# A change to a kernel

A Trainium2 kernel in raw Bass. Each change is traced through the code before it is run; then its result is given, and at the end why.

## The inputs

From the reference program:

~~~python
kernel_name = 'mk_seq_postln_d2_jaxref_r4_6f1f05'
~~~

The reference program's inputs, by name, type and shape:

~~~text
L0_attn_x: float32 [1, 2048, 512]
L0_attn_Wq: float32 [512, 512]
L0_attn_Wk: float32 [512, 512]
L0_attn_Wv: float32 [512, 512]
L0_attn_Wo: float32 [512, 512]
L0_attn_lq1: float32 [16]
L0_attn_lk1: float32 [16]
L0_attn_lq2: float32 [16]
L0_attn_lk2: float32 [16]
L0_ffn_G: float32 [512, 8]
L0_ffn_gate_w: float32 [8, 64, 512]
L0_ffn_up_w: float32 [8, 64, 512]
L0_ffn_down_w: float32 [8, 512, 64]
L0_ffn_lora_A: float32 [8, 16, 512]
L0_ffn_lora_B: float32 [8, 512, 16]
L1_attn_W_in: float32 [8512, 512]
L1_attn_conv_w: float32 [4352, 1, 4]
L1_attn_conv_b: float32 [4352]
L1_attn_dt_bias: float32 [64]
L1_attn_A_log: float32 [64]
L1_attn_D_param: float32 [64]
L1_attn_norm_w: float32 [4096]
L1_attn_W_out: float32 [512, 4096]
L1_ffn_w_gate: int8 [512, 2048]
L1_ffn_w_up: int8 [512, 2048]
L1_ffn_w_down: int8 [2048, 512]
L1_ffn_s_gate: float32 [2048]
L1_ffn_s_up: float32 [2048]
L1_ffn_s_down: float32 [512]
~~~

## The kernel

This version passes the check below. Parts that the changes do not touch are left out, as marked.

~~~python
import math
from contextlib import ExitStack
import concourse.bass as bass
from concourse import mybir
F32 = mybir.dt.float32
F32R = mybir.dt.float32r
BF16 = mybir.dt.bfloat16
ALU = mybir.AluOpType
ACT = mybir.ActivationFunctionType
AX = mybir.AxisListType
ds = bass.ds
P = 128
T = 2048
E = 512
TT = T // P
EK = E // P
CHUNK = 512
NCH = T // CHUNK
LN_EPS = 1e-5
NEG = -3.0e38
HD = 16
PAIRS = 16
VD = 2 * HD
LAMBDA_INIT = 0.8 - 0.6 * math.exp(-0.3 * 12)
def constants(nc, g):
    made = g.sem("constants_made")
    with nc.Block() as block:
        @block.gpsimd
        def _(pool):
# ... lines 30 to 42 stand in the diff
    pe.matmul(out, lh, rl, start=False, stop=False)
    return pe.matmul(out, lh, rh, start=False, stop=stop)
def qkv(nc, g, xT, Wq, Wk, Wv, QD, KD):
    with ExitStack() as ctx:
        sb = lambda name, shape, dt=F32: ctx.enter_context(nc.sbuf_tensor(name, shape, dt))
# ... lines 48 to 50 left out
        xraw = sb("xraw", [P, 2, T])
        NS = 4
        sh = sb("qk_high", [P, NS, CHUNK], F32R)
        sl = sb("qk_low", [P, NS, CHUNK], F32R)
        ps = [ctx.enter_context(nc.psum_tensor(f"qkv_ps{i}", [P, CHUNK], F32)) for i in range(8)]
# ... lines 56 to 59 left out
        prod, high, low = g.sem("qk_prod"), g.sem("qk_high"), g.sem("qk_low")
        out = [g.sem(f"qk_out{i}") for i in range(NS)]
        v_prod, v_done = g.sem("v_prod"), g.sem("v_done")
        outs = [(w, m, c) for c in range(NCH) for w in range(2) for m in range(EK)]
        with nc.Block() as block:
            @block.sync
            def _(sp):
# ... lines 67 to 74 left out
                for n, (w, m, c) in enumerate(outs):
                    sp.wait_ge(low, n + 1)
                    for part, s in enumerate((sh, sl)):
# ... lines 78 to 101 left out
            def _(dve):
                for w in range(3):
                    dve.wait_ge(w_high, w + 1)
                    dve.tensor_tensor(wl[w][:, :, :], wraw[w][:, :, :], wh[w][:, :, :].bitcast(F32),
                                      ALU.subtract).then_inc(w_low, 1)
                    if w < 2:
                        for k in range(2 * w, 2 * w + 2):
                            dve.wait_ge(x_high, k + 1)
                            dve.tensor_tensor(g.xl[:, k, :], xraw[:, k % 2, :], g.xh[:, k, :].bitcast(F32),
                                              ALU.subtract).then_inc(x_low, 1)
                for n, (w, m, c) in enumerate(outs):
                    dve.wait_ge(high, n + 1)
                    dve.scalar_tensor_tensor(out=sl[:, n % NS, :], in0=ps[n % 8][:, :], scalar=(HD ** -0.5, 1.0)[w],
                                             in1=sh[:, n % NS, :].bitcast(F32), op0=ALU.mult,
                                             op1=ALU.subtract).then_inc(low, 1)
            @block.tensor
            def _(pe):
                pe.wait_ge(w_low, 2)
                pe.wait_ge(x_low, EK)
                for n, (w, m, c) in enumerate(outs):
                    if n >= 8:
                        pe.wait_ge(low, n - 7)
                    for k in range(EK):
                        mm = product3(pe, ps[n % 8][:, :],
                                      (wh[w][:, k, m * P:(m + 1) * P], wl[w][:, k, m * P:(m + 1) * P]),
                                      (g.xh[:, k, c * CHUNK:(c + 1) * CHUNK], g.xl[:, k, c * CHUNK:(c + 1) * CHUNK]),
# ... lines 128 to 130 left out
                for i in range(TT):
                    if i < 8:
                        pe.wait_ge(low, len(outs) - 7 + i)
                    else:
                        pe.wait_ge(v_done, i - 7)
                    for k in range(EK):
                        mm = product3(pe, ps[i % 8][:, :],
                                      (g.xh[:, k, i * P:(i + 1) * P], g.xl[:, k, i * P:(i + 1) * P]),
                                      (wh[2][:, k, :], wl[2][:, k, :]), start=(k == 0), stop=(k == EK - 1))
# ... lines 140 to 299 stand in the diff
                dve.wait_ge(lam, 2)
                for n in range(2):
                    dve.tensor_reduce(le[:, n:n + 1], lp[:, n, :], AX.X, ALU.add).then_inc(lam_sum, 1)
                dve.wait_ge(lam_exp, 1)
                dve.tensor_tensor(le[:, 0:1], le[:, 3:4], le[:, 2:3], ALU.subtract).then_inc(lam, 1)
# ... lines 305 to 349 stand in the diff
    w_high, w_low = g.sem(f"sw_{what}_high"), g.sem(f"sw_{what}_low")
    with nc.Block() as block:
        @block.sync
        def _(sp):
            for n, (src, raw, hi, lo) in enumerate(items):
                if n >= 2:
                    sp.wait_ge(w_low, n - 1)
                sp.dma_start(raw, src).then_inc(w_in[n % 2], 16)
        @block.scalar
        def _(act):
            for n, (src, raw, hi, lo) in enumerate(items):
                act.wait_ge(w_in[n % 2], 16 * (n // 2 + 1))
                act.activation(hi, raw, ACT.Copy).then_inc(w_high, 1)
        @block.vector
        def _(dve):
            for n, (src, raw, hi, lo) in enumerate(items):
                dve.wait_ge(w_high, n + 1)
                dve.tensor_tensor(lo, raw, hi.bitcast(F32), ALU.subtract).then_inc(w_low, 1)
def rms_norm(nc, g, A):
    with ExitStack() as ctx:
        sb = lambda name, shape, dt=F32: ctx.enter_context(nc.sbuf_tensor(name, shape, dt))
# ... lines 371 to 374 left out
        with nc.Block() as block:
            @block.scalar
            def _(act):
                for i in range(TT):
                    if i >= 2:
                        act.wait_ge(summed, i - 1)
                    act.activation(sq[:, i % 2, :], A[:, i, :], ACT.Square).then_inc(squared, 1)
                act.wait_ge(biased, 1)
                act.activation(ms[:, :, :], ms[:, :, :], ACT.Sqrt).then_inc(rooted, 1)
# ... lines 384 to 398 left out
def turn(nc, g, X, xh, xl, mv=None):
    tag = g.tag()
    with ExitStack() as ctx:
        rstd = ctx.enter_context(nc.sbuf_tensor(f"rstd{tag}", [P, TT], F32))
        tp = [ctx.enter_context(nc.psum_tensor(f"turn{tag}_{b}", [P, EK, P], F32)) for b in range(LOADB)]
        eps, root, inv, normed = (g.sem(f"{n}{tag}") for n in ("ln_eps", "ln_root", "ln_inv", "ln_normed"))
        turned, high, low = (g.sem(f"{n}{tag}") for n in ("turned", "turn_high", "turn_low"))
        with nc.Block() as block:
            @block.scalar
            def _(act):
                if mv is not None:
                    act.wait_ge(eps, 1)
                    act.activation(rstd[:, :], rstd[:, :], ACT.Sqrt).then_inc(root, 1)
                for i in range(TT):
                    act.wait_ge(turned, i + 1)
                    act.activation(xh[:, :, i * P:(i + 1) * P], tp[i % LOADB][:, :, :], ACT.Copy).then_inc(high, 1)
# ... lines 415 to 451 left out
            def _(sp):
                for i in range(TT):
                    if i >= NB:
                        sp.wait_ge(added, i - NB + 1)
                    sp.dma_start(xin[:, i % NB, :], x_dram[i * P:(i + 1) * P, :]).then_inc(x_in[i % NB], 16)
            @block.tensor
            def _(pe):
                for i in range(TT):
                    if i >= NB:
                        pe.wait_ge(added, i - NB + 1)
                    for k in range(EK):
                        mm = product3(pe, ps[i % NB][:, :], (ah[:, k, i * P:(i + 1) * P], al[:, k, i * P:(i + 1) * P]),
                                      (wh[:, k, :], wl[:, k, :]), start=(k == 0), stop=(k == EK - 1))
                    mm.then_inc(done, 1)
# ... lines 466 to 475 left out
EX = 8
# ... lines 477 to 479 left out
def moe(nc, g, X, xh, xl, W, mv):
    AR = EX * RANK + EX
    with ExitStack() as ctx:
        sb = lambda name, shape, dt=F32: ctx.enter_context(nc.sbuf_tensor(name, shape, dt))
# ... lines 484 to 491 left out
        with ExitStack() as inner:
            ps = [inner.enter_context(nc.psum_tensor(f"moe_ar{b}", [P, AR], F32)) for b in range(4)]
            made, prod, read_l, read_r = g.sem("moe_made"), g.sem("moe_prod"), g.sem("moe_read_l"), g.sem("moe_read_r")
            step, exped = g.sem("moe_step"), g.sem("moe_exped")
            with nc.Block() as block:
                @block.gpsimd
                def _(pool):
                    pool.memset(lower[:, :, :], 1.0).then_inc(made, 1)
                    pool.wait_ge(made, 1)
                    pool.affine_select(out=lower[:, :, :], in_=lower[:, :, :], compare_op=ALU.is_gt, fill=0.0, base=0,
                                       pattern=[[1, EX], [-1, EX]], channel_multiplier=0).then_inc(made, 1)
                @block.tensor
                def _(pe):
                    for i in range(TT):
                        if i >= 4:
                            pe.wait_ge(read_r, i - 3)
                        for k in range(EK):
                            mm = product3(pe, ps[i % 4][:, :], (xh[:, k, i * P:(i + 1) * P], xl[:, k, i * P:(i + 1) * P]),
                                          (W["first"][0][:, k, :], W["first"][1][:, k, :]), start=(k == 0), stop=(k == EK - 1))
                        mm.then_inc(prod, 1)
                @block.scalar
                def _(act):
                    for i in range(TT):
                        act.wait_ge(prod, i + 1)
                        act.activation(lr[:, i, :], ps[i % 4][:, 0:EX * RANK], ACT.Copy).then_inc(read_l, 1)
                    act.wait_ge(step, 2)
                    act.activation(ex[:, :, :], ex[:, :, :], ACT.Exp).then_inc(exped, 1)
# ... lines 519 to 557 left out
        pb = lambda n, s: ctx.enter_context(nc.psum_tensor(n, s, F32))
# ... lines 559 to 561 left out
        turned, high, low, down = g.sem("moe_turned"), g.sem("moe_high"), g.sem("moe_low"), g.sem("moe_down")
# ... lines 563 to 644 left out
    return tuple(ctx.enter_context(nc.sbuf_tensor(f"{name}_{s}", shape, F32R)) for s in ("high", "low"))
NH = 64
# ... lines 647 to 649 left out
TAPS = 4
CL = P
XO, BO, DTO = DI, 2 * DI, 2 * DI + 2 * NS
GH = 4
GROUPS = NH // GH
# ... lines 655 to 660 left out
def scan_inputs(nc, g, xh, xl, W, ch, dt_bias, A_log, D):
    with ExitStack() as ctx:
        sb = lambda name, shape, dt=F32: ctx.enter_context(nc.sbuf_tensor(name, shape, dt))
# ... lines 664 to 667 left out
        bias = sb("si_bias", [P, NH])
# ... lines 669 to 677 left out
                def _(sp):
                    sp.dma_start(bias[:, :], dt_bias.partition_broadcast(P)).then_inc(vec_in, 16)
                    sp.dma_start(eA[:, :], A_log.partition_broadcast(P)).then_inc(vec_in, 16)
# ... lines 681 to 732 left out
        step, exped = g.sem("si_step"), g.sem("si_exped")
# ... lines 734 to 736 left out
            def _(act):
                act.wait_ge(step, 2)
                act.activation(u, u, ACT.Exp, scale=-1.0).then_inc(exped, 1)
# ... lines 740 to 763 left out
        upto, after, ones = sb("si_upto", [P, P]), sb("si_after", [P, P]), sb("si_ones", [P, P])
        made, summed, sexp, copied = g.sem("si_made"), g.sem("si_summed"), g.sem("si_sexp"), g.sem("si_copied")
# ... lines 766 to 779 left out
                def _(pe):
                    pe.wait_ge(made, 5)
                    for q, m in enumerate((upto, after, ones)):
                        for hf in range(HALVES):
                            pe.matmul(ps[2 * q + hf][:, :, :], m[:, :], dA[:, hf * HC:(hf + 1) * HC, :],
                                      start=True, stop=True).then_inc(summed, 1)
                @block.scalar
                def _(act):
                    for q in range(3):
                        for hf in range(HALVES):
                            act.wait_ge(summed, 2 * q + hf + 1)
                            act.activation(sm[:, :, hf, q + 1, :, :],
                                           ps[2 * q + hf][:, :, :].rearrange("p c (g h) -> p g c h", h=GH), ACT.Exp).then_inc(sexp, 1)
                @block.vector
                def _(dve):
                    for hf in range(HALVES):
                        dve.tensor_copy(sm[:, :, hf, 0, :, :],
                                        z[:, hf * HC:(hf + 1) * HC, :].rearrange("p c (g h) -> p g c h", h=GH)).then_inc(copied, 1)
                @block.sync
                def _(sp):
                    sp.wait_ge(sexp, 6)
                    sp.wait_ge(copied, 2)
                    sp.dma_start(D["small"], sm[:, :, :, :, :, :].rearrange("p g f k c h -> p (g f k c h)")).then_inc(stored, 16)
                    sp.dma_start(D["C"], CT).then_inc(stored, 16)
                    sp.wait_ge(stored, 32)
# ... lines 805 to 873 left out
def scan_half(nc, g, hf, S, D, Wg, WoT, tables, hist, ssq_dram, acc_dram):
    NBK = HT // CHUNK
    CB4 = CHUNK // CL
    first = hf * GROUPS
    with ExitStack() as ctx:
        sb = lambda name, shape, dt=F32: ctx.enter_context(nc.sbuf_tensor(f"{name}_{hf}", shape, dt))
        pb = lambda name, shape: ctx.enter_context(nc.psum_tensor(f"{name}_{hf}", shape, F32))
# ... lines 881 to 918 left out
        with nc.Block() as block:
# ... lines 920 to 1151 left out
            def _(dve):
                def conv(G, blk, j):
# ... lines 1154 to 1166 left out
                    for tap in range(TAPS):
                        src = xr[j][blk][:, tap:tap + CHUNK]
# ... lines 1169 to 1172 left out
                        else:
                            dve.wait_ge(S["conv_step"], n + 1 + tap)
                            last = tap == TAPS - 1
# ... lines 1176 to 1184 left out
                with dve.Fori(first, first + GROUPS) as G:
                    for s in range(-1, SLOTS):
# ... lines 1187 to 1223 left out
                        if s in (2, 4, 6, 8):
                            p = s // 2 - 1
                            blk, at = p // 2, (p % 2) * 2 * CL
# ... lines 1227 to 1242 left out
def scan_end(nc, g, X, x_dram, acc_dram, ssq_dram, mv):
    with ExitStack() as ctx:
        sb = lambda name, shape, dt=F32: ctx.enter_context(nc.sbuf_tensor(name, shape, dt))
# ... lines 1246 to 1251 left out
        made, summed, step, root = g.sem("se_made"), g.sem("se_summed"), g.sem("se_step"), g.sem("se_root")
# ... lines 1253 to 1255 left out
            def _(pool):
                pool.memset(ones[:, :], 1.0).then_inc(made, 1)
            @block.sync
            def _(sp):
                sp.dma_start(ssq[:, :], ssq_dram).then_inc(ss_in, 16)
                sp.dma_start(X[:, :, :], x_dram.rearrange("(i p) n -> p i n", p=P)).then_inc(x_in, 16)
                for i in range(TT):
                    if i >= 4:
                        sp.wait_ge(added, i - 3)
                    sp.dma_start(acc[:, i % 4, :], acc_dram[:, i, :]).then_inc(a_in[i % 4], 16)
            @block.tensor
            def _(pe):
                pe.wait_ge(made, 1)
                pe.wait_ge(ss_in, 16)
                for i in range(TT):
                    mm = pe.matmul(ps[:, i:i + 1], ssq[:, i * P:(i + 1) * P], ones[:, :], start=True, stop=True)
                mm.then_inc(summed, 1)
            @block.scalar
            def _(act):
                act.wait_ge(step, 1)
                act.activation(rstd[:, :], rstd[:, :], ACT.Sqrt).then_inc(root, 1)
# ... lines 1277 to 1293 left out
FT = FF // P
def ffn(nc, g, X, xT_dram, Wgate, Wup, Wdown, scales, s_down, st_all):
    with ExitStack() as ctx:
        sb = lambda name, shape, dt=F32: ctx.enter_context(nc.sbuf_tensor(name, shape, dt))
        pb = lambda name: ctx.enter_context(nc.psum_tensor(name, [P, CHUNK], F32))
# ... lines 1299 to 1312 left out
        gate, up, silu, fused, high, low = (g.sem("ff_" + n) for n in ("gate", "up", "silu", "fused", "high", "low"))
        down, scaled, added, stats, kept = (g.sem("ff_" + n) for n in ("down", "scaled", "added", "stats", "kept"))
        rows = [(W[k * P:(k + 1) * P, :], w[:, k, :]) for W, w in ((Wgate, wg), (Wup, wu)) for k in range(EK)]
# ... lines 1316 to 1318 left out
        ITER, PER = 2, 2 * FT
        with nc.Block() as block:
# ... lines 1321 to 1394 left out
            def _(dve):
# ... lines 1396 to 1399 left out
                with dve.Fori(0, ITER) as it:
                    for t in range(PER + 1):
# ... lines 1402 to 1410 left out
                        if t >= 1 and t % FT == 0:
                            b = t // FT - 1
                            dve.wait_ge(down, it * PER + t)
                            for i in range(4):
# ... lines 1415 to 1420 left out
                                dve.tensor_tensor(res[:, i % 2, :], row, tmp[:, :], ALU.add).then_inc(added, 1)
                                dve.wait_ge(added, n + 1)
                                dve.bn_stats(stt[:, i % 2, :], res[:, i % 2, :]).then_inc(stats, 1)
def norm_out(nc, g, X, st_all, out):
    with ExitStack() as ctx:
        mv = ctx.enter_context(nc.sbuf_tensor("no_mv", [P, TT, 2], F32))
        rstd = ctx.enter_context(nc.sbuf_tensor("no_rstd", [P, TT], F32))
        eps, root, inv, normed, stored = (g.sem("no_" + n) for n in ("eps", "root", "inv", "normed", "stored"))
        aggr = g.sem("no_aggr")
        with nc.Block() as block:
            @block.scalar
            def _(act):
                act.wait_ge(eps, 1)
                act.activation(rstd[:, :], rstd[:, :], ACT.Sqrt).then_inc(root, 1)
            @block.vector
            def _(dve):
# ... lines 1437 to 1439 left out
                dve.tensor_scalar(rstd[:, :], mv[:, :, 1], LN_EPS, None, ALU.add).then_inc(eps, 1)
                dve.wait_ge(root, 1)
                dve.reciprocal(rstd[:, :], rstd[:, :]).then_inc(inv, 1)
                dve.wait_ge(inv, 1)
                for i in range(TT):
                    dve.tensor_scalar(X[:, i, :], X[:, i, :], mv[:, i, 0:1], rstd[:, i:i + 1], ALU.subtract,
                                      ALU.mult).then_inc(normed, 1)
            @block.sync
            def _(sp):
                for i in range(0, TT, 2):
                    sp.wait_ge(normed, i + 2)
                    sp.dma_start(out[i * P:(i + 2) * P, :].rearrange("(i p) n -> p i n", p=P), X[:, i:i + 2, :]).then_inc(stored, 16)
                sp.wait_ge(stored, 16 * TT // 2)
class Shared:
    def __init__(self, nc, ctx):
        self.nc, self.ctx, self.turns, self.sems = nc, ctx, 0, []
# ... lines 1456 to 1461 stand in the diff
    def sem(self, name):
        self.sems.append(self.nc.alloc_semaphore(name=name))
        return self.sems[-1]
    def end_stage(self):
        self.nc.clear_and_free_semaphores(self.sems)
# ... lines 1467 to 1471 left out
def keep(nc, g, name, pairs):
    stored = g.sem("kept_" + name)
    with nc.Block() as block:
        @block.sync
        def _(sp):
            for src, dst in pairs:
                sp.dma_start(dst, src).then_inc(stored, 16)
            sp.wait_ge(stored, 16 * len(pairs))
def two_layers(nc, x, xT, Wq, Wk, Wv, Wo, lq1, lk1, lq2, lk2, first, gate, up, down, lora_b, scan_first, chan_table,
# ... lines 1481 to 1484 left out
    with ExitStack() as ctx:
        g = Shared(nc, ctx)
        QD, KD = dram("q_parts", [2, E, T]), dram("k_parts", [2, E, T])
        x2 = dram("x2", [T, E])
        D = dict(small=dram("scan_small", [P, GROUPS * HALVES * KINDS * HC * GH]), sums=dram("scan_sums", [3, NH, T], BF16),
                 B=dram("scan_B", [P, TT, NS]), C=dram("scan_C", [P, T]), CB=dram("scan_CB", [P, TT, P]),
                 state=dram("scan_state", [GROUPS, P, GC]), xT=[dram("x2_high", [P, EK, T]), dram("x2_low", [P, EK, T])])
        x3_parts = [dram("x3_high", [P, EK, T]), dram("x3_low", [P, EK, T])]
        acc_dram, ssq_dram = dram("scan_acc", [P, TT, E]), dram("scan_ssq", [P, T])
        mv = g.sbuf("row_stats", [P, TT, 2])
        hist = g.sbuf("conv_history", [P, 2 * GROUPS + 2, TAPS - 1])
        constants(nc, g)
        def split(c, name, src, rows, cols, raw):
            hi, lo = parts(nc, c, name, [P, rows, cols])
            slot = raw[:, 0:rows * cols].rearrange("p (k n) -> p k n", k=rows)
            return (by_row(src), slot, hi[:, :, :], lo[:, :, :]), (hi, lo)
        with nc.sbuf_tensor("V_then_X", [P, TT, E], F32) as X:
            g.V = X
            with nc.sbuf_tensor("xh", [P, EK, T], F32R) as g.xh, nc.sbuf_tensor("xl", [P, EK, T], F32R) as g.xl:
                qkv(nc, g, xT, Wq, Wk, Wv, QD, KD)
            with nc.sbuf_tensor("A", [P, TT, E], F32) as g.A:
                attention(nc, g, QD, KD, (lq1, lk1, lq2, lk2))
                g.end_stage()
                with ExitStack() as c:
                    ah, al = parts(nc, c, "aT", [P, EK, T])
                    raw = c.enter_context(nc.sbuf_tensor("wo_raw", [P, EK * E], F32))
# ... lines 1511 to 1515 left out
            with ExitStack() as c:
                xh, xl = parts(nc, c, "xT", [P, EK, T])
                turn(nc, g, X, xh, xl, mv)
                with ExitStack() as c2:
                    raw = [c2.enter_context(nc.sbuf_tensor(f"moe_raw{b}", [P, EK * E], F32)) for b in range(2)]
# ... lines 1521 to 1531 left out
                with ExitStack() as c2:
                    raw = c2.enter_context(nc.sbuf_tensor("scan_raw", [P, EK * 2 * NS + EK * NH], F32))
# ... lines 1534 to 1539 left out
                        def _(sp):
                            sp.dma_start(chan[:, :, :], chan_table).then_inc(chan_in, 16)
                            sp.wait_ge(chan_in, 16)
                        @block.vector
                        def _(dve):
                            dve.memset(hist[:, :, :], 0.0).then_inc(hist_zero, 1)
# ... lines 1546 to 1551 left out
        with nc.sbuf_tensor("X_1", [P, TT, E], F32) as X:
# ... lines 1553 to 1557 left out
            with nc.sbuf_tensor("out_stats", [P, TT, 6], F32) as st_all:
                ffn(nc, g, X, x3_parts, w_gate, w_up, w_down, scales, s_down, st_all)
                norm_out(nc, g, X, st_all, out)
def kernel(**inputs):
# ... lines 1562 to 1573 left out
    args = dict(
        x=x, xT=c(x.T), Wq=i["L0_attn_Wq"], Wk=i["L0_attn_Wk"], Wv=i["L0_attn_Wv"], Wo=i["L0_attn_Wo"],
        lq1=i["L0_attn_lq1"], lk1=i["L0_attn_lk1"], lq2=i["L0_attn_lq2"], lk2=i["L0_attn_lk2"],
        first=c(np.concatenate([i["L0_ffn_lora_A"].reshape(-1, E).T, i["L0_ffn_G"]], 1)),
# ... lines 1578 to 1596 left out
~~~

## The check

Each version is built for the chip and then run in the instruction-level simulator with its race detector on. The run must end, and the outputs must be finite and agree with the reference within bounds. A version can fail by a data race, a semaphore race, a deadlock, NaN or inf, wrong values, a read of memory that it has not written, or a refusal by the build. The simulator fills memory that was never written with NaN and refuses most reads of bytes that still belong to an earlier tile.

## Change 1, to the kernel above

~~~diff
--- before.py
+++ after.py
@@ -30,13 +30,16 @@
             pool.memset(g.ident[:, :], 0.0).then_inc(made, 1)
             pool.memset(g.identb[:, :], 0.0).then_inc(made, 1)
             pool.memset(g.causal[:, :], 0.0).then_inc(made, 1)
-            pool.wait_ge(made, 3)
+            pool.memset(g.causalT[:, :], 0.0).then_inc(made, 1)
+            pool.wait_ge(made, 4)
             for m in (g.ident, g.identb):
                 pool.affine_select(out=m[:, :], in_=m[:, :], compare_op=ALU.not_equal, fill=1.0, base=0,
                                    pattern=[[-1, P]], channel_multiplier=1).then_inc(made, 1)
             pool.affine_select(out=g.causal[:, :], in_=g.causal[:, :], compare_op=ALU.is_ge, fill=NEG, base=0,
                                pattern=[[-1, P]], channel_multiplier=1).then_inc(made, 1)
-            pool.wait_ge(made, 6)
+            pool.affine_select(out=g.causalT[:, :], in_=g.causalT[:, :], compare_op=ALU.is_ge, fill=NEG, base=0,
+                               pattern=[[1, P]], channel_multiplier=-1).then_inc(made, 1)
+            pool.wait_ge(made, 8)
 def product3(pe, out, lhs, rhs, start=True, stop=True):
     (lh, ll), (rh, rl) = lhs, rhs
     pe.matmul(out, ll, rh, start=start, stop=False)
@@ -140,160 +143,228 @@
                     mm.then_inc(v_prod, 1)
 def attention(nc, g, QD, KD, lams):
     ITER = PAIRS // 2
-    order = list(range(0, TT, 2)) + list(range(TT - 1, 0, -2))
-    rows = [(b, i) for b in range(2) for i in order]
-    NR = len(rows)
-    HALF = 1024
-    halves = [1 + (i >= TT // 2) for _, i in rows]
-    groups = [(i + 4) // 4 for _, i in rows]
-    u0 = [2 * sum(halves[:r]) for r in range(NR + 1)]
-    g0 = [sum(groups[:r]) for r in range(NR + 1)]
-    NU, NG = u0[NR], g0[NR]
-    twos = [2 * sum(h == 2 for h in halves[:r]) for r in range(NR + 1)]
-    NT = twos[NR]
-    LOADS = 16
+    PARTS = 3 * HD
+    FULL = PARTS + 2
+    OUT = 64 + VD + 1
+    units = [(c, j) for c in range(NCH) for j in range(4 * c + 4)]
+    chunks = [(i, s, c) for i in range(TT) for s in range(2) for c in range(i // 4 + 1)]
+    NU, NC = len(units), len(chunks)
+    ends = [units.index((c, 4 * c + 3)) for c in range(NCH)]
+    AHEAD, PER = 8, 3
+    M_AT = NU - 3
+    def width(u):
+        c, j = units[u]
+        return CHUNK - P * max(j - 4 * c, 0)
+    def chunk_range(u):
+        first = min(max(u - AHEAD, 0) * PER, NC)
+        return range(first, min(first + PER, NC) if u >= AHEAD else first)
+    assert chunk_range(M_AT - 2).stop == NC
     with ExitStack() as ctx:
         sb = lambda name, shape, dt=F32: ctx.enter_context(nc.sbuf_tensor(name, shape, dt))
         QS = [sb(f"QS{b}", [P, T], F32R) for b in range(2)]
         KS = [sb(f"KS{b}", [P, T], F32R) for b in range(2)]
-        Pr = [[sb(f"probs{s}_{b}", [P, T]) for b in range(3)] for s in range(2)]
-        awT = [sb(f"awT{b}", [P, 4, P]) for b in range(2)]
-        part = sb("part_max", [P, 2, 2])
-        nm = sb("neg_max", [P, 2, 2])
-        L = sb("sums", [P, 2, 2, 2])
-        Ls = sb("row_sums", [P, 2, 2])
-        rL = sb("inv_sums", [P, 2, 2])
-        rr = sb("ratio", [P, 2])
+        VS = [sb(f"VS{b}", [P, TT, 2, OUT]) for b in range(2)]
+        PT = [sb(f"probs{b}", [P, 2, CHUNK]) for b in range(3)]
+        OT = [sb(f"outT{b}", [P, CHUNK]) for b in range(2)]
+        part = sb("part_max", [P, TT, 2, NCH])
+        nm = sb("neg_max", [P, 2, TT])
+        mp = sb("neg_max_parts", [P, P], F32R)
+        mT = sb("neg_max_turned", [P, P], F32R)
+        rL = sb("inv_sums", [P, 4, 2])
+        r2 = sb("weight2", [P, 4])
+        o1, o2 = sb("out1", [P, 4, VD]), sb("out2", [P, 4, VD])
         lv = sb("lambda_vecs", [P, 4, HD])
         lp = sb("lambda_products", [P, 2, HD])
         le = sb("lambda_sums", [P, 4])
-        slot = [ctx.enter_context(nc.psum_tensor(f"score{i}", [P, HALF], F32)) for i in range(3)]
-        tp = ctx.enter_context(nc.psum_tensor("awT_ps", [P, 4, P], F32))
-        po = ctx.enter_context(nc.psum_tensor("pv_ps", [P, VD], F32))
-        lam_in, lam = g.sem("lam_in"), g.sem("lam")
-        lam_sum, lam_exp = g.sem("lam_sum"), g.sem("lam_exp")
-        loaded = [g.sem("qk_loaded0"), g.sem("qk_loaded1")]
-        scored, part_ready, max_ready = g.sem("scored"), g.sem("part_ready"), g.sem("max_ready")
-        exped, sums_ready, inv_ready, ratio_ready = g.sem("exped"), g.sem("sums"), g.sem("inv"), g.sem("ratio")
-        combined, turned, turned_out = g.sem("combined"), g.sem("turned"), g.sem("turned_out")
-        pv_done, pv_part, pv_read = g.sem("pv_done"), g.sem("pv_part"), g.sem("pv_read")
+        pa = [ctx.enter_context(nc.psum_tensor(f"max_scores{i}", [P, CHUNK], F32)) for i in range(2)]
+        pb = [ctx.enter_context(nc.psum_tensor(f"prob_scores{i}", [P, 2, CHUNK], F32)) for i in range(2)]
+        po = ctx.enter_context(nc.psum_tensor("times_v", [P, CHUNK], F32))
+        tp = ctx.enter_context(nc.psum_tensor("turned_out", [P, 4, P], F32))
+        setup, lam_in, lam, lam_sum, lam_exp = (g.sem("at_" + n) for n in ("setup", "lam_in", "lam", "lam_sum", "lam_exp"))
+        loaded, max_in = [[g.sem(f"{n}{b}") for b in range(2)] for n in ("at_loaded", "at_max_in")]
+        max_scored, max_part, max_all = g.sem("max_scored"), g.sem("max_part"), g.sem("max_all")
+        max_high, max_low, max_turned, max_copied = (g.sem("max_" + n) for n in ("high", "low", "turned", "copied"))
+        scored, exped, v_staged, pv = g.sem("scored"), g.sem("exped"), g.sem("v_staged"), g.sem("pv")
+        out_copied, out_turned, out_inv, out_weight = (g.sem("out_" + n) for n in ("copied", "turned", "inv", "weight"))
+        out_weighed, out_read, out_done = g.sem("out_weighed"), g.sem("out_read"), g.sem("out_done")
         def load(sp, b, pair):
             for s in range(2):
-                for r in range(4):
+                for r in range(3):
                     at = 64 * s + HD * r
-                    sp.dma_start(QS[b][at:at + HD, :].bitcast(F32), QD[r // 2, ds(pair * VD + s * HD, HD), :]).then_inc(loaded[b], 16)
-                    sp.dma_start(KS[b][at:at + HD, :].bitcast(F32), KD[r % 2, ds(pair * VD + s * HD, HD), :]).then_inc(loaded[b], 16)
+                    for dst, src, which in ((QS, QD, r // 2), (KS, KD, r % 2)):
+                        sp.dma_start(dst[b][at:at + HD, :].bitcast(F32), src[which, ds(pair * VD + s * HD, HD), :]).then_inc(loaded[b], 16)
+        def max_rows(sp, b, n):
+            sp.wait_ge(max_copied, n)
+            for k in range(2):
+                for s in range(2):
+                    at = (2 * k + s) * TT
+                    sp.dma_start(QS[b][64 * s + PARTS + k:64 * s + PARTS + k + 1, :].bitcast(F32),
+                                 mT[at:at + TT, :].bitcast(F32)).then_inc(max_in[b], 16)
         with nc.Block() as block:
+            @block.gpsimd
+            def _(pool):
+                for b in range(2):
+                    pool.memset(KS[b][:, :].bitcast(F32), 1.0).then_inc(setup, 1)
+                for b in range(2):
+                    pool.memset(VS[b][:, :, :, :], 0.0).then_inc(setup, 1)
+                pool.memset(mp[:, :].bitcast(F32), 0.0).then_inc(setup, 1)
+                pool.memset(part[:, :, :, :], NEG).then_inc(setup, 1)
+                pool.wait_ge(setup, 6)
+                for b in range(2):
+                    for s in range(2):
+                        pool.memset(VS[b][:, :, s, 64 * s + VD], 1.0).then_inc(setup, 1)
             @block.sync
             def _(sp):
                 for n, v in enumerate(lams):
                     sp.dma_start(lv[:, n, :], v.partition_broadcast(P)).then_inc(lam_in, 16)
+                sp.wait_ge(setup, 2)
+                load(sp, 0, 0)
+                max_rows(sp, 0, 1)
+                def stage(it, b, last):
+                    sp.wait_ge(scored, it * 2 * NU + b * NU)
+                    load(sp, 1 - b, 2 * it + b if last and b else 2 * it + b + 1)
+                    max_rows(sp, 1 - b, 2 * it + b + 2)
+                with sp.Fori(0, ITER - 1) as it:
+                    for b in range(2):
+                        stage(it, b, False)
                 for b in range(2):
-                    load(sp, b, b)
-                with sp.Fori(1, ITER) as it:
-                    for b in range(2):
-                        sp.wait_ge(scored, (it - 1) * NU + u0[(b + 1) * TT])
-                        load(sp, b, 2 * it + b)
+                    stage(ITER - 1, b, True)
+                sp.wait_ge(loaded[0], (ITER + 1) * 16 * 12)
+                sp.wait_ge(max_in[0], (ITER + 1) * 64)
             @block.tensor
             def _(pe):
+                def max_scores(b, base, n):
+                    i, s, c = chunks[n]
+                    w = min(CHUNK, (i + 1) * P - c * CHUNK)
+                    pe.wait_ge(max_part, base + max(n - 1, 0))
+                    rows = slice(64 * s, 64 * s + PARTS)
+                    mm = pe.matmul(pa[n % 2][:, 0:w], QS[b][rows, i * P:(i + 1) * P], KS[b][rows, c * CHUNK:c * CHUNK + w],
+                                   start=True, stop=True)
+                    if c == i // 4:
+                        mm = pe.matmul(pa[n % 2][:, w - P:w], g.identb[:, :], g.causal[:, :], start=False, stop=True,
+                                       skip_group_check=True)
+                    mm.then_inc(max_scored, 1)
+                def turn_maxima(n):
+                    pe.wait_ge(max_low, n)
+                    pe.transpose(tp[:, 0, :], mp[:, :].bitcast(F32), g.ident[:, :]).then_inc(max_turned, 1)
+                def scores(p, b, u):
+                    c, j = units[u]
+                    w = width(u)
+                    pe.wait_ge(exped, p * NU + max(u - 1, 0))
+                    for s in range(2):
+                        rows = slice(64 * s, 64 * s + FULL)
+                        mm = pe.matmul(pb[u % 2][:, s, 0:w], KS[b][rows, j * P:(j + 1) * P],
+                                       QS[b][rows, (c + 1) * CHUNK - w:(c + 1) * CHUNK], start=True, stop=True)
+                        if j >= 4 * c:
+                            mm = pe.matmul(pb[u % 2][:, s, 0:P], g.identb[:, :], g.causalT[:, :], start=False, stop=True,
+                                           skip_group_check=True)
+                    mm.then_inc(scored, 1)
+                def times_v(p, b, u, chunk=None):
+                    c, j = units[u]
+                    w = width(u)
+                    pe.wait_ge(exped, p * NU + u + 1)
+                    if u == 0:
+                        pe.wait_ge(v_staged, (p + 1) * 2)
+                    if j == 0:
+                        pe.wait_ge(out_copied, p * NCH + c)
+                    for s in range(2):
+                        mm = pe.matmul(po[0:OUT, CHUNK - w:CHUNK], VS[b][:, j, s, :], PT[u % 3][:, s, 0:w],
+                                       start=(j == 0 and s == 0), stop=(j == 4 * c + 3 and s == 1))
+                        if s == 0 and chunk is not None:
+                            max_scores(1 - b, (p + 1) * NC, chunk)
+                    mm.then_inc(pv, 1)
+                def turn_out(p, c):
+                    pe.wait_ge(out_copied, p * NCH + c + 1)
+                    pe.wait_ge(out_read, p * NCH + c)
+                    if c == 0 or c == NCH - 1:
+                        pe.wait_ge(max_copied, p + 1 + (c == NCH - 1))
+                    for k in range(4):
+                        mm = pe.transpose(tp[:, k, 0:OUT], OT[c % 2][0:OUT, k * P:(k + 1) * P], g.ident[0:OUT, 0:OUT])
+                    mm.then_inc(out_turned, 1)
+                pe.wait_ge(setup, 10)
+                pe.wait_ge(loaded[0], 16 * 12)
+                for n in range(NC):
+                    max_scores(0, 0, n)
+                turn_maxima(1)
                 with pe.Fori(0, ITER) as it:
-                    for t in range(NR + 2):
-                        todo = []
-                        if t < NR:
-                            b, i = rows[t]
-                            if i == order[0]:
-                                pe.wait_ge(loaded[b], (it + 1) * 16 * LOADS)
-                        def unit(n):
-                            u = u0[t] + n
-                            s, hf = n // halves[t], n % halves[t]
-                            cols = min(HALF, (i + 1) * P - hf * HALF)
-                            pe.wait_ge(exped, it * NU + max(u - 2, 0))
-                            diag = hf == halves[t] - 1
-                            for c in range(0, cols, CHUNK):
-                                w = min(CHUNK, cols - c)
-                                mm = pe.matmul(slot[u % 3][:, c:c + w], QS[b][64 * s:64 * s + 64, i * P:(i + 1) * P],
-                                               KS[b][64 * s:64 * s + 64, hf * HALF + c:hf * HALF + c + w],
-                                               start=True, stop=True)
-                            if diag:
-                                mm = pe.matmul(slot[u % 3][:, cols - P:cols], g.identb[:, :], g.causal[:, :],
-                                               start=False, stop=True, skip_group_check=True)
-                            mm.then_inc(scored, 1)
-                        def turn(n):
-                            r = t - 2
-                            gg = g0[r] + n
-                            if n == 0:
-                                pe.wait_ge(combined, it * NR + r + 1)
-                            pe.wait_ge(turned_out, it * NG + gg)
-                            for j in range(4 * n, min(4 * n + 4, rows[r][1] + 1)):
-                                mm = pe.transpose(tp[:, j % 4, :], Pr[0][r % 3][:, j * P:(j + 1) * P], g.ident[:, :])
-                            mm.then_inc(turned, 1)
-                        def times_v(n):
-                            r = t - 2
-                            br, ir = rows[r]
-                            gg = g0[r] + n
-                            pe.wait_ge(turned_out, it * NG + gg + 1)
-                            if n == 0:
-                                pe.wait_ge(pv_read, it * NR + r)
-                            for j in range(4 * n, min(4 * n + 4, ir + 1)):
-                                mm = pe.matmul(po[:, :], awT[gg % 2][:, j % 4, :], g.V[:, j, ds(it * 2 * VD + br * VD, VD)],
-                                               start=(j == 0), stop=(j == ir))
-                            if n == groups[r] - 1:
-                                mm.then_inc(pv_done, 1)
-                            else:
-                                mm.then_inc(pv_part, 1)
-                        nu = 2 * halves[t] if t < NR else 0
-                        ng = groups[t - 2] if t >= 2 else 0
-                        if ng:
-                            turn(0)
-                        for n in range(max(nu, ng)):
-                            if n < nu:
-                                unit(n)
-                            if n + 1 < ng:
-                                turn(n + 1)
-                            if n < ng:
-                                times_v(n)
+                    for b in range(2):
+                        p = it * 2 + b
+                        pe.wait_ge(max_in[b], (it + 1) * 64)
+                        for u in range(NU):
+                            scores(p, b, u)
+                            if u == AHEAD:
+                                pe.wait_ge(loaded[1 - b], (it + 1 + b) * 16 * 12)
+                            mine = list(chunk_range(u)) + [None] * PER
+                            if mine[0] is not None:
+                                max_scores(1 - b, (p + 1) * NC, mine[0])
+                            if u >= 1:
+                                times_v(p, b, u - 1, mine[1])
+                            if mine[2] is not None:
+                                max_scores(1 - b, (p + 1) * NC, mine[2])
+                            if u - 3 in ends:
+                                turn_out(p, ends.index(u - 3))
+                            if u == M_AT:
+                                pe.wait_ge(out_read, p * NCH + NCH - 1)
+                                turn_maxima(p + 2)
+                        times_v(p, b, NU - 1)
+                        turn_out(p, NCH - 1)
             @block.scalar
             def _(act):
                 act.wait_ge(lam_sum, 2)
                 act.activation(le[:, 2:4], le[:, 0:2], ACT.Exp).then_inc(lam_exp, 1)
                 with act.Fori(0, ITER) as it:
-                    for t in range(NR + 2):
-                        def exps(s):
-                            for hf in range(halves[t]):
-                                u = u0[t] + s * halves[t] + hf
-                                cols = min(HALF, (rows[t][1] + 1) * P - hf * HALF)
-                                if hf == 0:
-                                    act.wait_ge(max_ready, it * 2 * NR + 2 * t + s + 1)
-                                if hf == 0 and s == 0:
-                                    act.wait_ge(turned, it * NG + (g0[t - 2] if t >= 3 else 0))
-                                act.activation(Pr[s][t % 3][:, hf * HALF:hf * HALF + cols], slot[u % 3][:, 0:cols],
-                                               ACT.Exp, bias=nm[:, t % 2, s:s + 1],
-                                               accum_out=L[:, t % 2, s, hf:hf + 1]).then_inc(exped, 1)
-                        def out(n):
-                            gg = g0[t - 2] + n
-                            cnt = min(4, rows[t - 2][1] + 1 - 4 * n)
-                            act.wait_ge(turned, it * NG + gg + 1)
-                            r = max(x for x in range(NR) if g0[x] <= max(gg - 2, 0))
-                            if gg >= 2:
-                                last = gg - 2 == g0[r + 1] - 1
-                                if last:
-                                    act.wait_ge(pv_done, it * NR + r + 1)
-                                else:
-                                    act.wait_ge(pv_part, it * (NG - NR) + (gg - 2 - r) + 1)
-                            else:
-                                act.wait_ge(pv_done, it * NR)
-                            act.activation(awT[gg % 2][:, 0:cnt, :], tp[:, 0:cnt, :], ACT.Copy).then_inc(turned_out, 1)
-                        ng = groups[t - 2] if t >= 2 else 0
-                        for n in range(min(2, ng)):
-                            out(n)
-                        if t < NR:
-                            exps(0)
-                        for n in range(2, ng):
-                            out(n)
-                        if t < NR:
-                            exps(1)
+                    for b in range(2):
+                        p = it * 2 + b
+                        def copy_out(c):
+                            act.wait_ge(pv, p * NU + ends[c] + 1)
+                            act.wait_ge(out_turned, p * NCH + c - 1 if c or b else it * 2 * NCH)
+                            act.activation(OT[c % 2][0:OUT, :], po[0:OUT, :], ACT.Copy).then_inc(out_copied, 1)
+                        for u in range(NU):
+                            w = width(u)
+                            act.wait_ge(scored, p * NU + u + 1)
+                            act.wait_ge(pv, p * NU + max(u - 2, 0))
+                            act.activation(PT[u % 3][:, :, 0:w], pb[u % 2][:, :, 0:w], ACT.Exp).then_inc(exped, 1)
+                            if u - 1 in ends:
+                                copy_out(ends.index(u - 1))
+                        copy_out(NCH - 1)
             @block.vector
             def _(dve):
+                def maxima(base, ns):
+                    for n in ns:
+                        i, s, c = chunks[n]
+                        w = min(CHUNK, (i + 1) * P - c * CHUNK)
+                        dve.wait_ge(max_scored, base + n + 1)
+                        dve.tensor_reduce(part[:, i, s, c:c + 1], pa[n % 2][:, 0:w], AX.X, ALU.max).then_inc(max_part, 1)
+                def split_maxima(n):
+                    dve.wait_ge(max_part, n * NC)
+                    dve.tensor_reduce(nm[:, :, :].rearrange("p s i -> p i s"), part[:, :, :, :], AX.X, ALU.max,
+                                      negate=True).then_inc(max_all, 1)
+                    dve.wait_ge(max_all, n)
+                    flat = nm[:, :, :].rearrange("p s i -> p (s i)")
+                    dve.wait_ge(max_turned, n - 1)
+                    dve.tensor_copy(mp[:, 0:2 * TT], flat).then_inc(max_high, 1)
+                    dve.wait_ge(max_high, n)
+                    dve.tensor_tensor(mp[:, 2 * TT:4 * TT], flat, mp[:, 0:2 * TT].bitcast(F32), ALU.subtract).then_inc(max_low, 1)
+                def copy_maxima(n):
+                    dve.wait_ge(max_turned, n)
+                    if not isinstance(n, int):
+                        dve.wait_ge(*stored_before)
+                    dve.tensor_copy(mT[:, :], tp[:, 0, :]).then_inc(max_copied, 1)
+                def combine(p, c):
+                    n = p * NCH + c
+                    dve.wait_ge(out_turned, n + 1)
+                    sums = tp[:, :, :].rearrange("p k (s n) -> p k s n", s=2)[:, :, :, VD]
+                    dve.reciprocal(rL[:, :, :], sums).then_inc(out_inv, 1)
+                    dve.wait_ge(out_inv, n + 1)
+                    dve.tensor_scalar(r2[:, :], rL[:, :, 1], g.neg_lam[:, :], None, ALU.mult).then_inc(out_weight, 1)
+                    dve.tensor_tensor(o1[:, :, :], tp[:, :, 0:VD], rL[:, :, 0].unsqueeze(2).to_broadcast([P, 4, VD]),
+                                      ALU.mult).then_inc(out_weighed, 1)
+                    dve.wait_ge(out_weight, n + 1)
+                    dve.tensor_tensor(o2[:, :, :], tp[:, :, 64:64 + VD], r2[:, :].unsqueeze(2).to_broadcast([P, 4, VD]),
+                                      ALU.mult).then_inc(out_read, 1)
+                    dve.wait_ge(out_weighed, n + 1)
+                    dve.wait_ge(out_read, n + 1)
+                    dve.tensor_tensor(g.A[:, 4 * c:4 * c + 4, ds(p * VD, VD)], o1[:, :, :], o2[:, :, :], ALU.add).then_inc(out_done, 1)
                 dve.wait_ge(lam_in, 64)
                 for n in range(2):
                     dve.tensor_tensor(lp[:, n, :], lv[:, 2 * n, :], lv[:, 2 * n + 1, :], ALU.mult).then_inc(lam, 1)
@@ -305,45 +376,25 @@
                 dve.wait_ge(lam, 3)
                 dve.tensor_scalar(g.neg_lam[:, :], le[:, 0:1], -LAMBDA_INIT, None, ALU.add).then_inc(lam, 1)
                 dve.wait_ge(lam, 4)
+                dve.wait_ge(setup, 10)
+                maxima(0, range(NC))
+                split_maxima(1)
+                copy_maxima(1)
                 with dve.Fori(0, ITER) as it:
-                    for t in range(NR + 2):
-                        if t < NR:
-                            for s in range(2):
-                                for hf in range(halves[t]):
-                                    u = u0[t] + s * halves[t] + hf
-                                    cols = min(HALF, (rows[t][1] + 1) * P - hf * HALF)
-                                    dve.wait_ge(scored, it * NU + u + 1)
-                                    if halves[t] == 1:
-                                        dve.tensor_reduce(nm[:, t % 2, s:s + 1], slot[u % 3][:, 0:cols], AX.X, ALU.max,
-                                                          negate=True).then_inc(max_ready, 1)
-                                    else:
-                                        dve.tensor_reduce(part[:, s, hf:hf + 1], slot[u % 3][:, 0:cols], AX.X,
-                                                          ALU.max).then_inc(part_ready, 1)
-                                if halves[t] == 2:
-                                    dve.wait_ge(part_ready, 2 * (it * NT + twos[t] + s + 1))
-                                    dve.tensor_reduce(nm[:, t % 2, s:s + 1], part[:, s, :], AX.X, ALU.max,
-                                                      negate=True).then_inc(max_ready, 1)
-                        if 1 <= t <= NR:
-                            r = t - 1
-                            n = (rows[r][1] + 1) * P
-                            dve.wait_ge(exped, it * NU + u0[r + 1])
-                            dve.tensor_reduce(Ls[:, r % 2, :], L[:, r % 2, :, 0:halves[r]], AX.X, ALU.add).then_inc(sums_ready, 1)
-                            dve.wait_ge(sums_ready, it * NR + r + 1)
-                            dve.reciprocal(rL[:, r % 2, :], Ls[:, r % 2, :]).then_inc(inv_ready, 1)
-                            dve.wait_ge(inv_ready, it * NR + r + 1)
-                            dve.scalar_tensor_tensor(out=rr[:, r % 2:r % 2 + 1], in0=Ls[:, r % 2, 0:1],
-                                                     scalar=rL[:, r % 2, 1:2], in1=g.neg_lam[:, :], op0=ALU.mult,
-                                                     op1=ALU.mult).then_inc(ratio_ready, 1)
-                            dve.wait_ge(ratio_ready, it * NR + r + 1)
-                            dve.scalar_tensor_tensor(out=Pr[0][r % 3][:, 0:n], in0=Pr[1][r % 3][:, 0:n],
-                                                     scalar=rr[:, r % 2:r % 2 + 1], in1=Pr[0][r % 3][:, 0:n],
-                                                     op0=ALU.mult, op1=ALU.add).then_inc(combined, 1)
-                        if t >= 2:
-                            r = t - 2
-                            br, ir = rows[r]
-                            dve.wait_ge(pv_done, it * NR + r + 1)
-                            dve.tensor_scalar(g.A[:, ir, ds(it * 2 * VD + br * VD, VD)], po[:, :], rL[:, r % 2, 0:1],
-                                              None, ALU.mult).then_inc(pv_read, 1)
+                    for b in range(2):
+                        p = it * 2 + b
+                        for s in range(2):
+                            dve.tensor_copy(VS[b][:, :, s, 64 * s:64 * s + VD], g.V[:, :, ds(p * VD, VD)]).then_inc(v_staged, 1)
+                        for u in range(NU):
+                            maxima((p + 1) * NC, chunk_range(u))
+                            if u - 4 in ends:
+                                combine(p, ends.index(u - 4))
+                            if u == M_AT - 1:
+                                split_maxima(p + 2)
+                            if u == M_AT:
+                                stored_before = (max_in[b], (it + 1) * 64)
+                                copy_maxima(p + 2)
+                        combine(p, NCH - 1)
 LOADB = 4
 def split_weights(nc, g, what, items):
     w_in = [g.sem(f"sw_{what}_in{b}") for b in range(2)]
@@ -1456,6 +1507,7 @@
         self.ident = self.sbuf("ident", [P, P])
         self.identb = self.sbuf("identb", [P, P], BF16)
         self.causal = self.sbuf("causal", [P, P], BF16)
+        self.causalT = self.sbuf("causalT", [P, P], BF16)
         self.neg_lam = self.sbuf("neg_lam", [P, 1])
     def sbuf(self, name, shape, dt=F32):
         return self.ctx.enter_context(self.nc.sbuf_tensor(name, shape, dt))
~~~

### Trace

1. Hunks, in order.
   - `constants`: adds a memset and an `affine_select` on `g.causalT`. The waits become 4 and 8.
   - `attention` header: row lists become `units` and `chunks`. New SBUF is `VS`, `PT`, `OT`, `mp`, `mT`, `r2`, `o1`, `o2`. PSUM is `pa`, `pb`, `po`, `tp`. Most of the semaphores are new.
   - Pool: setup memsets, semaphore `setup`.
   - SP: `load` with 3 parts, and `max_rows` from `mT` into QS rows.
   - PE, ACT and DVE: transposed scores, exp, V product, turn, combine.
   - `Shared`: a `causalT` tile, bf16.

2. Constants. Four memsets precede `wait_ge(made, 4)`. Four selects follow, total 8, which matches. For causalT the expression is -p + i >= 0: with key p and query i, values at i >= p are kept and the rest become NEG. That is the correct mask for [key, query].

3. Space. PSUM is 2 + 2·2 + 1 + 1 = 8 banks exactly. SBUF holds V 32, A 32, QS/KS 32, VS 2·16·2·97·4 = 24.25, PT 12 and OT 4 KiB, about 137 KiB plus small tiles. It fits.

4. Counts. `NU` = 4+8+12+16 = 40 and `NC` = 8·(1+2+3+4) = 80. `ends` = 3, 11, 23, 39. `chunk_range(8)` is 0..2 and `chunk_range(34)` is 78..79; at 35 the stop is 80, so the assert holds. `M_AT` = 37.

5. Operand contents. `r//2` for Q gives high, high, low; `r%2` for K gives high, low, high: the three products in 48 rows. Rows 48 and 49 of K are 1.0 from the Pool memset, and those of Q come from `max_rows`. `load` waits `setup` >= 2, after both KS memsets. PE waits for 10; the Pool total is 2+2+1+1+4 = 10. QS rows 50 to 63 are never read, since `FULL` = 50.

6. Do the maxima reach the right columns? `flat` column is s·16+i, and the low part sits at 32 + s·16+i. After the transpose, partition (2k+s)·16+i holds tile i. `at = (2 * k + s) * TT` matches, and 16×128 flattens to query i·128+q. The two sides have different shapes, [1, 2048] and [16, 128], with equal element counts. Whether the builder accepts that is not shown. All partitions are named through dim 0, so no misaddressing arises. Unused mp columns 64..127 are zeroed, and unused `part` entries stay NEG.

7. `pa` reuse: chunk n waits `max_part` >= base+n-1, so reduce n-2 is done. At n = 0 and 1 the base covers every earlier reduce. DVE adds 80 per pair. `split_maxima(p + 2)` waits (p+2)·80, reached at u = 34 and asked at u = 36.

8. `pb` and `PT`: `scores` at u waits exped p·40+u-1, so exp u-2 has left that slot. ACT exp u waits pv p·40+u-2, so product u-3 is finished before PT[u%3] is rewritten. Since 40%3 = 1, the slot restarts unevenly; at u = 0 the wait pv >= p·40 covers all earlier products, so this is safe.

9. `po`: `start` is set only at j=0, s=0, where w = 512 for every c, so the bank's bits are cleared once and all columns written. j=0 waits out_copied p·4+c. The last product, with `stop`, covers only 128 columns. The Trainium skill says `last_mm` has no effect, so values are right; a builder group check is not visible. VS keeps zeros and ones outside V: s=0 feeds rows 0..32, s=1 rows 64..96. The sums land at columns 32 and 96 of `tp`, which `[:, :, :, VD]` picks.

10. ACT copy to OT[c%2]: c=2 waits out_turned p·4+1, so turn 0 is complete. c=0, b=1 waits p·4-1, covering c=2 of the previous pair. c=0, b=0 waits for all earlier ones. PE turns at u = 6, 14, 26 and the end; copies come after exp 4, 12, 24 and the end. Product 4 at PE u=5 waits for copy 0, whose needs are scored 5 and pv 4, both issued already. No cycle there.

11. `tp` is shared by turns and maxima. `turn_out(c)` waits out_read p·4+c. Before the increment, reciprocal and `o1` have read on the strict-FIFO Vector queue. `turn_maxima(p+2)` waits out_read p·4+3; combine 2 runs at DVE u=27. Turn c=3 waits max_copied p+2, and c=0 waits p+1. `copy_maxima` reads all 128 columns of a full transpose. The bank is never written by PE while DVE reads it.

12. `mT` is rewritten at p's u=37: is the earlier DMA finished reading? `stored_before` is max_in[b], (it+1)·64, exactly the four DMAs for pair p. `mp` waits max_turned n-1. RAW steps `max_all` and `max_high` are waited, and combine waits `out_inv`, `out_weight`, `out_weighed` and `out_read`.

13. SP stage p waits scored p·40, so pair p-1 has released buffer 1-b, then loads p+1. PE at u=8 waits loaded[1-b]: b=0 gives (it+1)·192, b=1 gives (it+2)·192. Each load is 2·3·2 = 12 DMAs, which matches. Increments for the next load come only after later scores, so full counts stay unambiguous. The final b=1 stage reloads pair 15 as a dummy; the tail waits of 9·192 and 9·64 match 9 loads and 9 row writes, and max_copied reaches 17.

14. VS staging: before pair p, DVE has passed `combine(p-1, 3)`, so PE reads of pair p-2 are over. PE waits v_staged (p+1)·2. The ones columns are disjoint from the copied ones.

15. Legality. `o1` and `o2` each have one PSUM input. Pool touches only SBUF. KS ones are written as F32 and read as F32R; 1.0 is exact, though a producer-rounding check of the builder is not visible. PE row starts are 0 and 64. The mask matmuls follow, into the same bank, from the full array, and PE writes land in order.

16. Numerics: the score minus the high and low max parts is about 0 at most, so exp stays bounded and each sum is about 1. Weights 1/L1 and neg_lam/L2 equal the old ratio form.

17. Weighing: no count, slot or value fault appears. What remains is builder behaviour for the reshaping DMA, the partial `stop` and the F32 memset. The riskiest access is the rewrite of `mT`, closed by `dve.wait_ge(*stored_before)`. A pass is forecast.

Verdict before the run: it passes the check (chance of passing: 77 in 100).

### Result

The version passed the check.

## Why change 1 passed

A near version failed with a semaphore race:

~~~text
SemaphoreRace: Pool (I-4448) clears semaphore 126:at_max_in0 from 576 to 0 but is not ordered after these increments of it, which may then land after it:
  SP (I-1215) (incremented it to 528)
  SP (I-1216) (incremented it to 544)
  SP (I-1217) (incremented it to 560)
  SP (I-1218) (incremented it to 576)
~~~

From that version to this one:

~~~diff
--- before.py
+++ after.py
@@ -222,8 +222,5 @@
                 max_rows(sp, 0, 1)
                 def stage(it, b, last):
-                    if last or b:
-                        sp.wait_ge(scored, it * 2 * NU + b * NU)
-                    else:
-                        sp.wait_ge(scored, it * 2 * NU)
+                    sp.wait_ge(scored, it * 2 * NU + b * NU)
                     load(sp, 1 - b, 2 * it + b if last and b else 2 * it + b + 1)
                     max_rows(sp, 1 - b, 2 * it + b + 2)
@@ -233,4 +230,6 @@
                 for b in range(2):
                     stage(ITER - 1, b, True)
+                sp.wait_ge(loaded[0], (ITER + 1) * 16 * 12)
+                sp.wait_ge(max_in[0], (ITER + 1) * 64)
             @block.tensor
             def _(pe):
~~~

The easiest place to break was the end of the stage. SP's last `stage`, with b = 1, calls `max_rows(sp, 0, ...)`: four DMAs that take `max_in[0]` from 512 to 576, for a pair that is never scored. PE's `pe.wait_ge(max_in[b], (it + 1) * 64)` and DVE's `stored_before` stop at 8·64 = 512 for b = 0. Only the tail line `sp.wait_ge(max_in[0], (ITER + 1) * 64)` waits for 576 before the stage ends and `g.end_stage()` clears the semaphores.

The near version lacked that wait, and its message names exactly the increments to 528, 544, 560 and 576 as unordered with Pool's clear of `at_max_in0`. The rule, from the message, is that a clear must be ordered after every increment of the semaphore made before it. The Trainium skill's "DMA: Bandwidth & Descriptors" adds that only the full count means the data has landed.

The companion wait on `loaded[0]` repeats one PE already makes: at it = 7, b = 1, it waits (7+2)·192 = 1728, which equals 9·16·12. Inside the loop, `dve.wait_ge(*stored_before)` orders the rewrite of `mT` after its DMAs, but DVE's wait on `max_turned` before it already does so, since PE waits for the same count of `max_in[b]` before it turns the next maxima. Removing that line was not run.

On a chip. No chip run of this version is shown, and a pass in the simulator leaves that open.

The trace in hindsight. The forecast was right. Step 13 decided it: it counted the dummy reload and 9 row writes against the tail waits, though it did not say that no other wait reaches 576 on `max_in[0]` or name the later clear. Step 16 is false in "each sum is about 1": each sum is at least about 1, because the maximum contributes about 1 and other terms add up to the row length. The doubts in steps 6, 9 and 15, on the reshaping DMA, the partial `stop` and the F32 memset of F32R rows, rested on unseen behaviour of the checks; the build and simulator accepted all three.

To carry over. When a loop is pipelined so that its last trip prefetches data nobody uses, compare the final count of each DMA semaphore with the largest value any engine waits for before the semaphores are cleared.
